# A change to a kernel

A Trainium2 kernel in raw Bass. Each change is traced through the code before it is run; then its result is given, and at the end why.

## The inputs

From the reference program:

~~~python
kernel_name = 'mk_hybrid_d2_jaxref_r8_e9b8e3'
~~~

The reference program's inputs, by name, type and shape:

~~~text
L0_attn_a_x: float32 [4, 1024, 128]
L0_attn_a_ln_gamma: float32 [128]
L0_attn_a_ln_beta: float32 [128]
L0_attn_a_W_up: float32 [128, 128]
L0_attn_a_b_up: float32 [128]
L0_attn_a_conv_w: float32 [64, 1, 3]
L0_attn_a_conv_b: float32 [64]
L0_attn_a_W_delta: float32 [64, 64]
L0_attn_a_b_delta: float32 [64]
L0_attn_a_W_B: float32 [64, 32]
L0_attn_a_W_C: float32 [64, 32]
L0_attn_a_A_log: float32 [64, 32]
L0_attn_a_D: float32 [64]
L0_attn_a_W_down: float32 [64, 128]
L0_attn_a_b_down: float32 [128]
L0_attn_b_W: float32 [128, 128]
L0_ffn_w_router: float32 [128]
L0_ffn_W_qkv: float32 [384, 128]
L0_ffn_W_out: float32 [128, 128]
L0_ffn_g1: float32 [128]
L0_ffn_g2: float32 [128]
L0_ffn_W1: float32 [341, 128]
L0_ffn_W2: float32 [341, 128]
L0_ffn_W3: float32 [128, 341]
L1_attn_a_WQ: float32 [128, 128]
L1_attn_a_WK: float32 [128, 128]
L1_attn_a_WV: float32 [128, 128]
L1_attn_a_WO: float32 [128, 128]
L1_attn_b_ln_g: float32 [128]
L1_attn_b_ln_b: float32 [128]
L1_attn_b_W_in: float32 [512, 128]
L1_attn_b_W_x: float32 [96, 256]
L1_attn_b_W_dt: float32 [256, 64]
L1_attn_b_b_dt: float32 [256]
L1_attn_b_W_out: float32 [128, 256]
L1_attn_b_conv_w: float32 [256, 1, 4]
L1_attn_b_conv_b: float32 [256]
L1_attn_b_A_log: float32 [256, 16]
L1_attn_b_D_param: float32 [256]
L1_attn_b_alpha: float32 [1]
L1_ffn_wqkv: float32 [2, 128, 1536]
L1_ffn_q_scale: float32 [2, 64]
L1_ffn_k_scale: float32 [2, 64]
L1_ffn_wo: float32 [2, 512, 128]
L1_ffn_ln_g: float32 [2, 128]
L1_ffn_ln_b: float32 [2, 128]
L1_ffn_w1: float32 [2, 128, 682]
L1_ffn_b1: float32 [2, 682]
L1_ffn_w2: float32 [2, 341, 128]
L1_ffn_b2: float32 [2, 128]
~~~

## The kernel

This version passes the check below. Parts that the changes do not touch are left out, as marked.

~~~python
from contextlib import ExitStack
import numpy as np
import concourse.bass as bass
from concourse import mybir
F32 = mybir.dt.float32
BF16 = mybir.dt.bfloat16
U32 = mybir.dt.uint32
ALU = mybir.AluOpType
ACT = mybir.ActivationFunctionType
AX_X = mybir.AxisListType.X
P = 128
D = 128
BATCH, SEQ = 4, 1024
TOK = BATCH * SEQ
TILES = TOK // P
TPB = SEQ // P
BANK = 512
MASKED = -1.0e30
STAGES = (1, 2, 3, 4, 5, 6, 7, 8)
class Count:
    def __init__(self, sem):
        self.sem, self.base = sem, 0
    def at(self, n):
        return self.base + n
# ... lines 25 to 28 left out
def layernorm(k, second_eps=None, pool_first=None, sp_first=None):
# ... lines 30 to 32 left out
    stats, moments, factor = (k.count(n) for n in ("ln_stats", "ln_moments", "ln_factor"))
    STEPS = 4 if second_eps is None else 9
    with ExitStack() as mem:
        def sb(name, shape):
            return mem.enter_context(nc.sbuf_tensor(k.name("ln_" + name), [P, TILES] + shape, F32))
        ST, MV = sb("stats", [6]), sb("moments", [2])
        VAR, RSTD, VAR2, RSTD2, LESS, SHIFT = (sb(n, []) for n in ("var", "rstd", "var2", "rstd2", "less", "shift"))
        block = mem.enter_context(nc.Block())
# ... lines 41 to 44 left out
        def of_act(t):
            return second_eps is None and t % 2 == 1
# ... lines 47 to 66 left out
        def _(sp):
            if sp_first:
                sp_first(sp)
        @block.scalar
        def _(act):
            for q in range(BATCH):
                act.wait_ge(factor.sem, factor.at(STEPS * (q + 1)))
                for t in tiles(q):
                    if second_eps is not None:
                        act.activation(k.ZZ[:, t, :], X[:, t, :], ACT.Identity, scale=RSTD2[:, t:t + 1], bias=SHIFT[:, t:t + 1])
                    elif of_act(t):
                        act.activation(k.Zpad[:, k.zindex(t), :], X[:, t, :], ACT.Identity, scale=RSTD[:, t:t + 1], bias=SHIFT[:, t:t + 1])
        @block.gpsimd
        def _(pool):
# ... lines 81 to 83 left out
            for q in range(BATCH):
# ... lines 85 to 90 left out
                if second_eps is not None:
# ... lines 92 to 96 left out
                    pool.tensor_scalar(row(VAR, q), row(VAR2, q), 1.0, second_eps, ALU.mult, ALU.add).then_inc(factor.sem, 1)
# ... lines 98 to 103 left out
                pool.tensor_tensor(row(SHIFT, q), row(LESS, q), row(RSTD if second_eps is None else RSTD2, q), ALU.mult).then_inc(factor.sem, 1)
# ... lines 105 to 107 left out
def scan(k, batches, halves_n, delta, du, parts, sel, a_col, fold, diag, u, out, gate, spare):
    nc = k.nc
    J, U = 16, 4
    LEAD = 5
    M = fold.shape[1]
    b_up, c_up, b_copied, decay_up, input_up, scanned, weighted, summed, y_taken = [
        k.count("scan_" + n) for n in ("b_up", "c_up", "b_copied", "decay_up", "input_up", "scanned", "weighted",
                                       "summed", "y_taken")]
    credited = (b_copied, input_up, scanned, weighted, summed, y_taken)
    for s in credited:
        s.passed(U)
    runs = [(b, hf) for b in range(batches) for hf in range(halves_n)]
    with ExitStack() as mem:
        ring = k.arena[4].rearrange("p (r s t) -> p r s t", r=2, t=SEQ)
        ring2 = k.arena6.rearrange("p (r s t) -> p r s t", r=3, t=SEQ)
# ... lines 123 to 127 left out
        block = mem.enter_context(nc.Block())
# ... lines 129 to 134 left out
        def steps(eng, body, begin=None):
            for o in range(len(runs)):
                if begin:
                    begin(o)
                with eng.Fori(0, J // U - 2) as jj:
                    for s in range(U):
                        body(o, jj * U + s, s)
                for j in range(J - 2 * U, J):
                    body(o, j, j % U)
        @block.sync
        def _(sp):
            for s in credited:
                sp.sem_inc(s.sem, U)
        @block.tensor
        def _(pe):
# ... lines 150 to 164 left out
            def body(o, j, s):
# ... lines 166 to 168 left out
                for c in range(2):
                    mm = pe.matmul(bank[6 + c][0:M, :], fold, weight[:, s % 2, c * BANK:(c + 1) * BANK], start=False,
# ... lines 171 to 180 left out
        def _(act):
# ... lines 182 to 186 left out
            def decay_of(o, j, s):
                b, hf = runs[o]
                act.wait_ge(scanned.sem, scanned.at(o * J + j - 1))
                act.activation(decay[:, s % 2], delta(b, hf), ACT.Exp, scale=a_col(hf, j)).then_inc(decay_up.sem, 1)
# ... lines 191 to 201 left out
        def _(pool):
            def body(o, j, s):
                i = o * J + j
                pool.wait_ge(b_copied.sem, b_copied.at(i + 1))
                pool.wait_ge(scanned.sem, scanned.at(i - 1))
                pool.tensor_tensor(inputs[:, s % 2], b_lane[:, s % 2], du(*runs[o]), ALU.mult).then_inc(input_up.sem, 1)
            steps(pool, body)
        @block.vector
        def _(dve):
            def scan_step(o, j, s):
# ... lines 212 to 214 left out
                dve.tensor_tensor_scan(state[s % U], decay[:, s % 2], inputs[:, s % 2], 0.0, ALU.mult, ALU.add).then_inc(
# ... lines 216 to 220 left out
            def body(o, j, s):
# ... lines 222 to 227 left out
                dve.tensor_tensor(weight[:, s % 2], state[s % U], two(2 + 2 * (s % 2)), ALU.mult).then_inc(weighted.sem, 1)
            scan_step(0, 0, 0)
            steps(dve, body, lambda o: take(o - 1) if o else None)
            take(len(runs) - 1)
    n = len(runs)
    for s in (b_up, c_up, b_copied, decay_up, input_up, scanned, weighted, summed):
        s.passed(n * J)
    y_taken.passed(n)
# ... lines 236 to 243 stand in the diff
    R = A[3][0:DI].rearrange("p (b t) -> p b t", b=BATCH)
    DELTA = A[1].rearrange("p (b t) -> p b t", b=BATCH)
    U = A[0].rearrange("p (b t) -> p b t", b=BATCH)
    DU = A[2].rearrange("p (b t) -> p b t", b=BATCH)
    TMP = A[4].rearrange("p (s t) -> p s t", t=SEQ)
    PARTS = A[5].bitcast(BF16).rearrange("p (m b t) -> p m b t", m=2, b=BATCH)
    NPART = 3 * NS
    bank, psum = k.bank, k.psum
    def two(first):
# ... lines 253 to 259 stand in the diff
                if b:
                    pe.wait_ge(normed.sem, normed.at(b))
                for j in range(TPB):
                    mm = pe.transpose(bank[j // 4][:, P * (j % 4):P * (j % 4 + 1)], k.ZZ[:, b * TPB + j, :], k.ident)
                mm.then_inc(turned.sem, 1)
                pe.wait_ge(normed.sem, normed.at(b + 1))
                if b:
                    pe.wait_ge(left.sem, left.at(b + 1))
                for c in range(2):
# ... lines 269 to 295 left out
        def _(act):
            for b in range(BATCH):
                act.wait_ge(right_up.sem, right_up.at(b + 1))
                act.activation(R[:, b, :], two(4)[0:DI, :], ACT.Silu, bias=w["b_right"]).then_inc(right.sem, 1)
                act.wait_ge(conv.sem, conv.at(KC * (b + 1)))
                act.activation(U[:, b, :], TMP[:, b % 2], ACT.Silu, bias=w["conv_b2"]).then_inc(u_up.sem, 1)
        @block.gpsimd
        def _(pool):
            bias = w["b_down_row"].unsqueeze(1).broadcast_to([P, TPB, D])
            for b in range(BATCH):
                pool.tensor_tensor(k.zpart(b), k.zpart(b), bias, ALU.add).then_inc(resid.sem, 1)
            for b in range(BATCH):
                pool.wait_ge(resid.sem, resid.at(b + 1))
                pool.tensor_tensor(k.xpart(b), k.xpart(b), k.zpart(b), ALU.add)
    names = ("d_up", "b_up", "c_up", "soft", "d_taken", "first", "rest", "mid", "parts", "delta")
# ... lines 311 to 316 stand in the diff
                if b:
                    pe.wait_ge(d_taken.sem, d_taken.at(b))
                    pe.wait_ge(soft.sem, soft.at(3 * b - 2))
                for c in range(2):
                    mm = pe.matmul(bank[c], w["delta2"], U[0:DI, b, c * BANK:(c + 1) * BANK], start=True, stop=True)
                mm.then_inc(d_up.sem, 1)
                for m in range(2):
                    if b:
                        pe.wait_ge(rest.sem, rest.at(2 * (b - 1) + m + 1))
                    for c in range(2):
                        mm = pe.matmul(bank[2 + 2 * m + c][0:NPART, :], w["bc3"][:, m, :], U[0:DI, b, c * BANK:(c + 1) * BANK],
# ... lines 328 to 330 left out
        def _(act):
            for b in range(BATCH):
# ... lines 333 to 338 left out
                act.activation(t, t, ACT.Exp, scale=-1.0).then_inc(soft.sem, 1)
                for m in range(2):
                    act.wait_ge(bc[m].sem, bc[m].at(b + 1))
                    act.activation(PARTS[0:NPART, m, b, :], two(2 + 2 * m)[0:NPART, :], ACT.Copy).then_inc(first.sem, 1)
                for m in range(2):
                    act.wait_ge(rest.sem, rest.at(2 * b + m + 1))
                    act.activation(PARTS[NS:2 * NS, m, b, :], TMP[NS:2 * NS, 2 + m, :], ACT.Copy)
                    act.activation(PARTS[2 * NS:NPART, m, b, :], TMP[2 * NS:NPART, 2 + m, :], ACT.Copy).then_inc(mid.sem, 1)
# ... lines 347 to 349 left out
        def _(dve):
            for b in range(BATCH):
                dve.wait_ge(soft.sem, soft.at(3 * b + 1))
                dve.tensor_scalar(DELTA[:, b, :], two(0), w["b_delta2"], 0.0, ALU.add, ALU.max).then_inc(d_taken.sem, 1)
                for m in range(2):
# ... lines 355 to 358 left out
                    dve.tensor_tensor(TMP[0:NPART, 2 + m, :], two(2 + 2 * m)[0:NPART, :], PARTS[0:NPART, m, b, :],
                                      ALU.subtract).then_inc(rest.sem, 1)
                for m in range(2):
                    dve.wait_ge(mid.sem, mid.at(2 * b + m + 1))
                    dve.tensor_tensor(PARTS[2 * NS:NPART, m, b, :], TMP[2 * NS:NPART, 2 + m, :],
                                      PARTS[2 * NS:NPART, m, b, :], ALU.subtract).then_inc(done.sem, 1)
                dve.wait_ge(d_taken.sem, d_taken.at(b + 1))
                dve.wait_ge(soft.sem, soft.at(3 * b + 3))
                dve.tensor_tensor(DELTA[:, b, :], DELTA[:, b, :], TMP[:, b % 2], ALU.add).then_inc(delta_up.sem, 1)
        @block.gpsimd
        def _(pool):
# ... lines 370 to 388 stand in the diff
    up, added = k.count("back_up"), k.count("back_added")
    with nc.Block() as block:
        @block.tensor
        def _(pe):
            for b in range(len(batches)):
                if b >= 2:
                    pe.wait_ge(added.sem, added.at(b - 1))
                for j in range(TPB):
                    o = k.bank[2 * (b % 2) + j // 4][:, P * (j % 4):P * (j % 4 + 1)]
                    t = (b * TPB + j) * P
                    for n, (src, wt) in enumerate(zip(sources, weights)):
                        mm = pe.matmul(o, src[:, t:t + P], wt, start=n == 0, stop=n == len(sources) - 1)
                mm.then_inc(up.sem, 1)
        @block.vector
        def _(dve):
            for b, seq in enumerate(batches):
                x = k.X[:, seq * TPB:(seq + 1) * TPB, :]
                y = k.psum[:, 2 * (b % 2) * BANK:(2 * (b % 2) + 2) * BANK].rearrange("p (j d) -> p j d", d=D)
                dve.wait_ge(up.sem, up.at(b + 1))
                if scale is None:
                    dve.tensor_tensor(x, x, y, ALU.add).then_inc(added.sem, 1)
                else:
                    dve.scalar_tensor_tensor(out=x, in0=y, scalar=scale, in1=x, op0=ALU.mult,
                                             op1=ALU.add).then_inc(added.sem, 1)
    for s in (up, added):
        s.passed(len(batches))
def mamba_large(k):
    nc, w, bank, psum = k.nc, k.w, k.bank, k.psum
    HV, KC, NS = 2, 4, 16
    RANK, GAP = 64, 32
    NPART = 3 * GAP
    PAIR = 2
    layernorm(k, second_eps=1e-5)
    FT = k.Zpad.rearrange("p t d -> p (t d)")[:, 0:TOK]
    turned, normed, resid = k.count("m7_turned"), k.count("m7_normed"), k.count("m7_residual")
    with nc.Block() as block:
        @block.gpsimd
        def _(pool):
            for b in range(BATCH):
                pool.tensor_tensor(k.xpart(b), k.xpart(b), k.zpart(b), ALU.add).then_inc(resid.sem, 1)
        @block.tensor
        def _(pe):
            for b in range(BATCH):
                for j in range(TPB):
                    mm = pe.transpose(bank[2 * b + j // 4][:, P * (j % 4):P * (j % 4 + 1)], k.ZZ[:, b * TPB + j, :], k.ident)
                mm.then_inc(turned.sem, 1)
        @block.vector
        def _(dve):
            for b in range(BATCH):
                dve.wait_ge(turned.sem, turned.at(b + 1))
                dve.wait_ge(resid.sem, resid.at(BATCH))
                dve.tensor_scalar(FT[:, b * SEQ:(b + 1) * SEQ], psum[:, 2 * b * BANK:(2 * b + 2) * BANK], w["ln7_g"], w["ln7_b"],
                                  ALU.mult, ALU.add).then_inc(normed.sem, 1)
    def quad(a):
        return a.rearrange("p (h b t) -> p h b t", h=HV, b=PAIR)
    U, DELTA, DU, R = (quad(k.arena[n]) for n in (0, 1, 2, 3))
    LEFT = k.arena_wide[:, 0:HV * PAIR * (SEQ + KC - 1)].rearrange("p (h b t) -> p h b t", h=HV, b=PAIR)
    TMP = quad(k.arena[4])
    REST = k.arena6.rearrange("p (s t) -> p s t", t=SEQ)
    PARTS = k.arena[5].bitcast(BF16)[:, 0:2 * PAIR * SEQ].rearrange("p (m b t) -> p m b t", m=2, b=PAIR)
    def two(first):
        return psum[:, first * BANK:(first + 2) * BANK]
    with ExitStack() as mem:
        selt = mem.enter_context(nc.sbuf_tensor("m7_sel", [NPART, NS * P], BF16))
        loaded = k.count("m7_sel_in")
        with nc.Block() as block:
            @block.sync
            def _(sp):
                sp.dma_start(selt[:, :], k.dram["c_sel7"]).then_inc(loaded.sem, 16)
                sp.wait_ge(loaded.sem, loaded.at(16))
        for pair in range(BATCH // PAIR):
            channels(k, pair, two, FT, LEFT, U, R, TMP, HV, KC, PAIR)
            deltas(k, two, U, DELTA, DU, TMP, REST, PARTS, HV, PAIR, RANK, GAP, NPART)
            scan(k, PAIR, HV, lambda b, hf: DELTA[:, hf, b, :], lambda b, hf: DU[:, hf, b, :],
                 lambda m, b, c: PARTS[0:NPART, m, b, c * BANK:(c + 1) * BANK],
                 lambda j: selt[:, bass.ds(j * P, P)], lambda hf, j: w["A7"][:, hf, bass.ds(j, 1)], k.ident,
                 lambda hf: w["D7"][:, hf, :], lambda b, hf, c: U[:, hf, b, c * BANK:(c + 1) * BANK],
                 lambda b, hf: R[:, hf, b, :], lambda b, hf: R[:, hf, b, :],
                 [k.arena[5][:, n * SEQ:(n + 1) * SEQ] for n in (2, 3)])
            project_back(k, [R[:, hf].rearrange("p b t -> p (b t)") for hf in range(HV)],
                         [w["w7_outT"][:, hf, :] for hf in range(HV)], range(pair * PAIR, (pair + 1) * PAIR), w["alpha"])
def channels(k, pair, two, FT, LEFT, U, R, TMP, HV, KC, PAIR):
    nc, w, bank = k.nc, k.w, k.bank
    left_up, right_up, left, right, conv = cs = [k.count("m7c_" + n) for n in ("left_up", "right_up", "left", "right", "conv")]
    with nc.Block() as block:
        @block.tensor
        def _(pe):
            for b in range(PAIR):
                for q in range(2 * HV):
                    n = b * HV + q % HV
                    if b:
                        done = left if q < HV else right
                        pe.wait_ge(done.sem, done.at((1 if q < HV else 0) + n - HV + 1))
                    for c in range(2):
                        at = (pair * PAIR + b) * SEQ + c * BANK
                        mm = pe.matmul(bank[2 * q + c], w["w7_inT"][:, q * P:(q + 1) * P], FT[:, at:at + BANK], start=True, stop=True)
                    mm.then_inc((left_up if q < HV else right_up).sem, 1)
        @block.vector
        def _(dve):
            dve.memset(LEFT[:, :, :, 0:KC - 1], 0.0).then_inc(left.sem, 1)
            for b in range(PAIR):
                for hf in range(HV):
                    n = b * HV + hf
                    dve.wait_ge(left_up.sem, left_up.at(n + 1))
                    dve.tensor_copy(LEFT[:, hf, b, KC - 1:], two(2 * hf)).then_inc(left.sem, 1)
                    dve.wait_ge(left.sem, left.at(n + 2))
                    acc, taps = TMP[:, hf, b, :], w["conv7_w"][:, hf, :]
                    dve.tensor_scalar(acc, LEFT[:, hf, b, 0:SEQ], taps[:, 0:1], None, ALU.mult).then_inc(conv.sem, 1)
                    for tap in range(1, KC):
                        dve.wait_ge(conv.sem, conv.at(KC * n + tap))
                        dve.scalar_tensor_tensor(out=acc, in0=LEFT[:, hf, b, tap:tap + SEQ], scalar=taps[:, tap:tap + 1],
                                                 in1=acc, op0=ALU.mult, op1=ALU.add).then_inc(conv.sem, 1)
        @block.scalar
        def _(act):
            for b in range(PAIR):
                for hf in range(HV):
                    act.wait_ge(right_up.sem, right_up.at(b * HV + hf + 1))
                    act.activation(R[:, hf, b, :], two(4 + 2 * hf), ACT.Silu).then_inc(right.sem, 1)
                for hf in range(HV):
                    act.wait_ge(conv.sem, conv.at(KC * (b * HV + hf + 1)))
                    act.activation(U[:, hf, b, :], TMP[:, hf, b, :], ACT.Silu, bias=w["conv7_b"][:, hf:hf + 1])
# ... lines 510 to 513 left out
def deltas(k, two, U, DELTA, DU, TMP, REST, PARTS, HV, PAIR, RANK, GAP, NPART):
    nc, w, bank = k.nc, k.w, k.bank
    names = ("t_up", "dt", "d_up", "b_up", "c_up", "size", "decay", "log", "d_taken", "first", "rest", "mid", "parts", "delta")
    t_up, dt_in, d_up, b_up, c_up, size, decay, log, d_taken, first, rest, mid, done, delta_up = [k.count("m7d_" + n) for n in names]
    bc = (b_up, c_up)
    DT = REST[0:RANK, 2:2 + PAIR, :]
    with nc.Block() as block:
        @block.tensor
        def _(pe):
            def part(b, m):
                if b:
                    pe.wait_ge(rest.sem, rest.at(2 * (b - 1) + m + 1))
                for c in range(2):
                    for hf in range(HV):
                        mm = pe.matmul(bank[2 + 2 * m + c][0:NPART, :], w["bc7"][:, m, hf, :],
                                       U[:, hf, b, c * BANK:(c + 1) * BANK], start=hf == 0, stop=hf == HV - 1)
                mm.then_inc(bc[m].sem, 1)
            for b in range(PAIR):
# ... lines 532 to 534 left out
                for c in range(2):
                    for hf in range(HV):
                        mm = pe.matmul(bank[c][0:RANK, :], w["w7_dtin"][:, hf, :], U[:, hf, b, c * BANK:(c + 1) * BANK],
# ... lines 538 to 551 left out
        def _(act):
            def first_part(b, m):
                act.wait_ge(bc[m].sem, bc[m].at(b + 1))
                act.activation(PARTS[0:NPART, m, b, :], two(2 + 2 * m)[0:NPART, :], ACT.Copy).then_inc(first.sem, 1)
            def second_part(b, m):
                act.wait_ge(rest.sem, rest.at(2 * b + m + 1))
                act.activation(PARTS[GAP:2 * GAP, m, b, :], REST[GAP:2 * GAP, m, :], ACT.Copy)
                act.activation(PARTS[2 * GAP:NPART, m, b, :], REST[2 * GAP:NPART, m, :], ACT.Copy).then_inc(mid.sem, 1)
            for b in range(PAIR):
# ... lines 561 to 564 left out
                for hf in range(HV):
                    act.wait_ge(size.sem, size.at(HV * b + hf + 1))
                    act.activation(TMP[:, hf, b, :], TMP[:, hf, b, :], ACT.Exp, scale=-1.0).then_inc(decay.sem, 1)
# ... lines 568 to 574 left out
        def _(dve):
# ... lines 576 to 578 left out
            def leave(b, m):
# ... lines 580 to 583 left out
                dve.tensor_tensor(REST[0:NPART, m, :], two(2 + 2 * m)[0:NPART, :], PARTS[0:NPART, m, b, :],
                                  ALU.subtract).then_inc(rest.sem, 1)
            def third_part(b, m):
                dve.wait_ge(mid.sem, mid.at(2 * b + m + 1))
                dve.tensor_tensor(PARTS[2 * GAP:NPART, m, b, :], REST[2 * GAP:NPART, m, :],
                                  PARTS[2 * GAP:NPART, m, b, :], ALU.subtract).then_inc(done.sem, 1)
            take_dt(0)
            for b in range(PAIR):
                leave(b, 0)
                for hf in range(HV):
                    n = HV * b + hf
                    dve.wait_ge(size.sem, size.at(n + 1))
                    dve.tensor_scalar(DELTA[:, hf, b, :], two(6 * hf), w["b7_dt"][:, hf:hf + 1], 0.0, ALU.add,
# ... lines 597 to 601 left out
                for hf in range(HV):
# ... lines 603 to 605 left out
                    dve.tensor_tensor(DELTA[:, hf, b, :], DELTA[:, hf, b, :], TMP[:, hf, b, :], ALU.add).then_inc(delta_up.sem, 1)
                third_part(b, 1)
        @block.gpsimd
        def _(pool):
            for b in range(PAIR):
                for hf in range(HV):
                    pool.wait_ge(delta_up.sem, delta_up.at(HV * b + hf + 1))
                    pool.tensor_tensor(DU[:, hf, b, :], DELTA[:, hf, b, :], U[:, hf, b, :], ALU.mult)
# ... lines 614 to 626 left out
def turn_stream(k, into, stride, lead):
    nc, bank = k.nc, k.bank
    turned, taken = k.count("turned"), k.count("turned_taken")
    with nc.Block() as block:
        @block.tensor
        def _(pe):
            for b in range(BATCH):
                for j in range(TPB):
                    mm = pe.transpose(bank[2 * b + j // 4][:, P * (j % 4):P * (j % 4 + 1)], k.Zpad[:, k.zindex(b * TPB + j), :], k.ident)
                mm.then_inc(turned.sem, 1)
        def take(eng, copy, b):
            eng.wait_ge(turned.sem, turned.at(b + 1))
            copy(into[:, b * stride + lead:b * stride + lead + SEQ], k.psum[:, 2 * b * BANK:(2 * b + 2) * BANK])
        @block.vector
        def _(dve):
            for b in range(0, BATCH, 2):
                take(dve, dve.tensor_copy, b)
        @block.scalar
        def _(act):
            for b in range(1, BATCH, 2):
                take(act, act.copy, b)
    turned.passed(BATCH)
def band_attention(k):
    nc, w, bank = k.nc, k.w, k.bank
    WIN, KEYS = 64, 256
    layernorm(k)
# ... lines 653 to 655 left out
    qw, q_up, scores, peak, probs, pt, pts, o_up, inverse, relu, added, cleared, resid = [k.count("band_" + n) for n in names]
    credited = (q_up, pts, relu, added, pt, o_up, inverse)
    with ExitStack() as mem:
        def sb(name, shape, dt=F32):
            return mem.enter_context(nc.sbuf_tensor("band_" + name, shape, dt))
        mask = sb("mask", [P, TPB, KEYS], BF16)
        PR, PT, Q, RO = (k.arena[3][:, at:at + 2 * n].rearrange("p (s t) -> p s t", s=2)
                         for at, n in ((0, 3 * P), (6 * P, 3 * P), (12 * P, P), (14 * P, D)))
        low, total, inv = (sb(n, [P, 2]) for n in ("low", "total", "inv"))
        with nc.Block() as block:
            @block.sync
            def _(sp):
                sp.dma_start(mask[:, :, :], k.dram["c_band"].rearrange("p (j c) -> p j c", j=TPB)).then_inc(cleared.sem, 16)
                for s in credited:
                    sp.sem_inc(s.sem, 2)
                sp.wait_ge(cleared.sem, cleared.at(16))
            @block.gpsimd
            def _(pool):
                pool.memset(PR, 0.0)
                pool.memset(ZT, 0.0)
# ... lines 676 to 687 left out
        with nc.Block() as block:
            @block.tensor
            def _(pe):
                def column(i):
                    return i * P + (i // TPB) * (2 * WIN)
                def query(i, s):
                    pe.wait_ge(q_up.sem, q_up.at(i - 1))
                    pe.matmul(bank[s][:, 0:P], w["W_band"], ZT[:, bass.ds(column(i) + WIN, P)], start=True,
                              stop=True).then_inc(qw.sem, 1)
                def score(i, s):
                    pe.wait_ge(q_up.sem, q_up.at(i + 1))
                    pe.matmul(bank[2 + s][:, 0:KEYS], Q[:, s, :], ZT[:, bass.ds(column(i), KEYS)], start=True, stop=False)
# ... lines 700 to 776 left out
            def _(pool):
                for b in range(BATCH):
                    add = pool.tensor_tensor(k.xpart(b), k.xpart(b), k.zpart(b), ALU.add)
                add.then_inc(resid.sem, 1)
def causal_attention(k):
    nc, w, bank = k.nc, k.w, k.bank
    HEADS, HD, STRIP = 16, 8, 32
    GROUPS, IN, PARTS = 4, 4, 3
    ROUNDS, SLOTS = BATCH * GROUPS, 4
# ... lines 786 to 790 left out
    PT = k.big[:, SLOTS * GROUP:(SLOTS + 2) * GROUP].rearrange("p (s h t) -> p s h t", s=2, h=IN)
# ... lines 792 to 802 left out
    layernorm(k, pool_first=clear)
# ... lines 804 to 810 left out
    loaded = [k.count(f"causal_loaded{s}") for s in range(SLOTS)]
    peaks_in = [k.count(f"causal_peaks_in{s}") for s in range(SLOTS)]
    with ExitStack() as mem:
        def sb(name, shape, dt=F32):
            return mem.enter_context(nc.sbuf_tensor("causal_" + name, shape, dt))
# ... lines 816 to 825 left out
        def load_round(sp, r, s):
            for m in range(2):
# ... lines 828 to 830 left out
                for a in range(PARTS):
                    for c in range(PARTS):
                        rows = slice((a * PARTS + c) * HD, (a * PARTS + c + 1) * HD)
                        sp.dma_start(QK[rows, s, m, :].rearrange("e (h t) -> e h t", h=IN), of_round[:, :, a if m else c, :]).then_inc(loaded[s].sem, 16)
        CH = [(c, m) for c in range(TOK // BANK) for m in range(2)]
        with nc.Block() as block:
            @block.sync
            def _(sp):
                for m in range(2):
                    sp.dma_start(mask[:, m, :], k.dram["c_causal"] if m == 0 else k.dram["c_causal_turned"]).then_inc(cleared.sem, 16)
                sp.dma_start(sums, k.dram["c_sums"]).then_inc(cleared.sem, 16)
                sp.wait_ge(vs_in.sem, vs_in.at(1))
                for hh in range(IN):
                    sp.dma_start(WS[STRIP * hh:STRIP * hh + HD, :, :],
                                 k.dram["L1_attn_a_WO"].rearrange("(g h e) d -> h e g d", g=GROUPS, h=IN)[hh]).then_inc(cleared.sem, 16)
                for s in range(SLOTS - 1):
                    sp.dma_start(QK[PEAK:PEAK + PARTS, s, 1, :], k.dram["c_ones"]).then_inc(cleared.sem, 16)
# ... lines 848 to 881 left out
            def _(pe):
                pe.wait_ge(vs_in.sem, vs_in.at(2))
                for i, (c, m) in enumerate(CH):
                    if i >= 4:
                        pe.wait_ge(left.sem, left.at(i - 3))
                    pe.matmul(bank[i % 4], WP[:, m, :], FT[:, c * BANK:(c + 1) * BANK], start=True, stop=True).then_inc(qk_up.sem, 1)
                    if m:
                        if c >= 4:
                            pe.wait_ge(v_in.sem, v_in.at(c - 3))
                        for j in range(4):
                            mm = pe.matmul(bank[4 + c % 4][:, j * P:(j + 1) * P], FT[:, c * BANK + j * P:c * BANK + (j + 1) * P], w["WV"],
                                           start=True, stop=True)
                        mm.then_inc(v_up.sem, 1)
            @block.scalar
            def _(act):
                def part_two(i):
                    c, m = CH[i]
                    act.wait_ge(left.sem, left.at(i + 1))
                    act.copy(parts[c // 2 % 2][:, m, 1, (c % 2) * BANK:][:, 0:BANK], REST[:, i % 2, :]).then_inc(second.sem, 1)
                for i, (c, m) in enumerate(CH):
                    act.wait_ge(qk_up.sem, qk_up.at(i + 1))
                    if c >= 4 and c % 2 == 0:
                        act.wait_ge(written[m][c // 2 - 2].sem, written[m][c // 2 - 2].at(16))
                    act.copy(parts[c // 2 % 2][:, m, 0, (c % 2) * BANK:][:, 0:BANK], bank[i % 4]).then_inc(first.sem, 1)
                    if i:
                        part_two(i - 1)
                part_two(len(CH) - 1)
            @block.vector
            def _(dve):
                for i, (c, m) in enumerate(CH):
                    dve.wait_ge(first.sem, first.at(i + 1))
                    if i >= 2:
                        dve.wait_ge(third.sem, third.at(i - 1))
                    dve.tensor_tensor(REST[:, i % 2, :], bank[i % 4], parts[c // 2 % 2][:, m, 0, (c % 2) * BANK:][:, 0:BANK],
                                      ALU.subtract).then_inc(left.sem, 1)
                    if m:
                        dve.wait_ge(v_up.sem, v_up.at(c + 1))
                        dve.tensor_copy(V.rearrange("p (b g) j c -> p b j g c", b=BATCH)[:, c // 2, 4 * (c % 2):4 * (c % 2) + 4, :, :],
                                        bank[4 + c % 4].rearrange("p (j g c) -> p j g c", j=4, g=GROUPS)).then_inc(v_in.sem, 1)
# ... lines 921 to 928 left out
        second_units, after = [], {}
# ... lines 930 to 957 left out
        for i, (_, heads, size) in enumerate(second_units):
# ... lines 959 to 971 left out
        with nc.Block() as block:
            @block.sync
            def _(sp):
# ... lines 975 to 992 left out
                def body(r, s, before, more, b, g):
# ... lines 994 to 997 left out
                    if not before:
                        sp.wait_ge(fed.sem, fed.at(1))
                        sp.dma_start(QK[PEAK:PEAK + PARTS, 3, 1, :], k.dram["c_ones"]).then_inc(loaded[3].sem, 16)
# ... lines 1001 to 1007 left out
            def _(pool):
                def split_maxima(r, n, s, count):
                    pool.wait_ge(s1_free.sem, s1_free.at(n + 1))
                    if count is not None:
                        pool.wait_ge(*count)
# ... lines 1013 to 1029 left out
                def body(r, s, before, more, b, g):
# ... lines 1031 to 1033 left out
                    if before and (not isinstance(r, int) or r + 3 < ROUNDS):
# ... lines 1035 to 1037 left out
                        pool.memset(QK[PEAK:PEAK + PARTS, (s + 3) % SLOTS, 0, :], 0.0).then_inc(zeroed.sem, 1)
# ... lines 1039 to 1041 left out
                    if more:
                        turn = b + 1 + (1 if s == 0 and before else 0)
                        split_maxima(r + 1, start + steps.index(("turn", 0)), s, (peaks_in[s].sem, peaks_in[s].at(turn * 16 * PARTS)))
                rounds(pool, body)
            @block.tensor
            def _(pe):
# ... lines 1048 to 1112 left out
                def feed(r, s, fill):
                    pe.wait_ge(loaded[s].sem, loaded[s].at(16 * (fill * 2 * PARTS * PARTS + (s == 3))))
# ... lines 1115 to 1122 left out
                def body(r, s, before, more, b, g):
# ... lines 1124 to 1126 left out
                    pe.wait_ge(peaks_in[s].sem, peaks_in[s].at(fill * 16 * PARTS))
# ... lines 1128 to 1148 left out
            def _(act):
# ... lines 1150 to 1154 left out
                def body(r, s, before, more, b, g):
                    for i, (kt, heads, size) in enumerate(second_units):
# ... lines 1157 to 1160 left out
                        if size > BANK:
                            place, into = k.psum[:, base + kt * P:base + 2 * BANK], PT[:, kt % 2, heads[0], kt * P:SEQ]
                        else:
                            stride = 2 * BANK // len(heads) if size > P else P
                            place = k.psum[:, base:base + len(heads) * stride].rearrange("p (h t) -> p h t", t=stride)[:, :, stride - size:]
                            into = PT[:, kt % 2, heads[0]:heads[0] + len(heads), kt * P:SEQ]
                        act.activation(into, place, ACT.Exp, scale=SCALE).then_inc(probs.sem, 1)
# ... lines 1168 to 1212 left out
    layernorm(k, sp_first=lambda sp: local_tables(k, sp))
# ... lines 1214 to 1218 left out
        def _(dve):
            for b in range(0, BATCH, 2):
                dve.tensor_tensor(k.xpart(b), k.xpart(b), k.zpart(b), ALU.add)
        @block.gpsimd
        def _(pool):
            for b in range(1, BATCH, 2):
                pool.tensor_tensor(k.xpart(b), k.xpart(b), k.zpart(b), ALU.add)
def local_tables(k, sp):
    d, loaded = k.dram, k.count("local_tables")
# ... lines 1228 to 1230 left out
    sp.dma_start(base, d["c_rope"].rearrange("p (j a m d) -> p j a m d", j=TPB, a=2, m=2)).then_inc(loaded.sem, 16)
    sp.dma_start(mask, d["c_local"].rearrange("p (m c) -> p m c", m=2)).then_inc(loaded.sem, 16)
    for depth in range(2):
        for m, name in enumerate(("q_scale", "k_scale")):
            row = d["L1_ffn_" + name][depth]
            sp.dma_start(scales[depth][:, 0, m, :], row.partition_broadcast(P)).then_inc(loaded.sem, 16)
            sp.dma_start(scales[depth][:, 1, m, 0:half], row[half:HD].partition_broadcast(P)).then_inc(loaded.sem, 16)
            sp.dma_start(scales[depth][:, 1, m, half:HD], row[0:half].partition_broadcast(P)).then_inc(loaded.sem, 16)
    sp.wait_ge(loaded.sem, loaded.at(16 * 14))
# ... lines 1240 to 1244 left out
def local_attention(k, depth):
# ... lines 1246 to 1249 left out
    A = k.arena
# ... lines 1251 to 1273 left out
    PT = cut(5, 0, 0, (HEADS, 2, P))
# ... lines 1275 to 1283 left out
        def _(sp):
            for s in credited:
                sp.sem_inc(s.sem, CREDIT)
        @block.vector
        def _(dve):
            scales = SC.rearrange("p m a d -> p (m a) d")
            for j in range(TPB):
                dve.tensor_tensor(TABLE[:, j].rearrange("p m a d -> p (m a) d"), BASE[:, j].rearrange("p m a d -> p (m a) d"),
                                  scales, ALU.mult)
            if depth == 0:
                dve.memset(KT[:, 0, :, 0:WIN], 0.0)
                dve.memset(k.Zpad[:, 0:TILES + BATCH + 1:TPB + 1, :], 0.0)
        @block.gpsimd
        def _(pool):
            if depth == 0:
                pool.memset(PR[:, :, :, 0:WIN], 0.0)
                pool.memset(QT, 0.0)
                pool.memset(V[:, RING - 1, :], 0.0)
# ... lines 1302 to 1316 left out
    with nc.Block() as block:
# ... lines 1318 to 1545 left out
        def _(pool):
            def fetch(i, s):
# ... lines 1548 to 1550 left out
                pool.tensor_copy(ZS[:, s, :], flat[:, bass.ds(k.zindex(i) * D - 64, KEYS)]).then_inc(zs_in.sem, 1)
# ... lines 1552 to 1582 left out
def load_layer(k, sp, depth, loaded):
# ... lines 1584 to 1600 left out
    for into, source in pairs:
        sp.dma_start(into, source).then_inc(loaded.sem, 16)
def gated_units(k, depth):
# ... lines 1604 to 1610 left out
    A = k.arena
# ... lines 1612 to 1637 left out
        def _(sp):
            for s in credited:
                sp.sem_inc(s.sem, CREDIT)
# ... lines 1641 to 1745 left out
        def _(pool):
            with pool.Fori(0, UNITS // 2) as v:
                for s in range(2):
                    u = v * 2 + s
                    pool.wait_ge(moments.sem, moments.at(u + 1))
                    pool.sem_inc(held.sem, 1)
                    pool.tensor_scalar(VAR[:, s, :], MV[:, s, :, 1], 1.0, EPS, ALU.mult, ALU.add).then_inc(rstd.sem, 1)
                    pool.wait_ge(rstd.sem, rstd.at(2 * u + 1))
                    pool.tensor_tensor(RSTD[:, s, :], VAR[:, s, :], k.minus_half[:, 0:UNIT], ALU.pow).then_inc(rstd.sem, 1)
# ... lines 1755 to 1759 left out
def routed_ffn(k):
# ... lines 1761 to 1770 left out
    A = k.arena
    layernorm(k)
# ... lines 1773 to 1780 left out
    PT = A[5][0:CAP, :].rearrange("p (b c r) -> p b c r", b=BATCH, c=HEADS // 2)
    at = [0]
    def place(*shape):
        n = int(np.prod(shape))
        names = "abcd"[:len(shape)]
        flat = k.arena6[:, at[0]:at[0] + n]
# ... lines 1787 to 1799 left out
    names = ("loaded", "resid", "routed", "score", "rank", "idx", "idx_up", "idxT", "hotr", "hott_up", "hott", "picked", "xs", "ss",
             "rs", "h", "h_up", "ht", "qk_up", "qk", "v_up", "v", "qb", "s_up", "soft", "exp", "e", "pt_up", "pt", "pv", "o", "ot_up",
             "ot", "xa_up", "xa", "up", "sil", "prod", "down", "y", "spread", "added")
    c = {n: k.count("route_" + n) for n in names}
    def inc(ins, name):
        return ins.then_inc(c[name].sem, 16 if name == "loaded" else 1)
# ... lines 1806 to 1808 left out
    with nc.Block() as block:
        @block.sync
        def _(sp):
            d = k.dram
            sp.dma_start(IOTA, d["c_iota"].partition_broadcast(P)).then_inc(c["loaded"].sem, 16)
            sp.dma_start(MASK, d["c_ranks"]).then_inc(c["loaded"].sem, 16)
            sp.dma_start(HEADMASK, d["c_heads"]).then_inc(c["loaded"].sem, 16)
            wait(sp, "loaded", 48)
        @block.gpsimd
        def _(pool):
            for b in range(BATCH):
                inc(pool.tensor_tensor(k.xpart(b), k.xpart(b), k.zpart(b), ALU.add), "resid")
            for n in range(2):
                wait(pool, "ss", T * (n + 1))
                inc(pool.tensor_scalar(MS[:, n, :], SS[:, n, :], 1.0 / D, EPS, ALU.mult, ALU.add), "rs")
                wait(pool, "rs", 2 * n + 1)
                inc(pool.tensor_tensor(RS[:, n, :], MS[:, n, :], k.minus_half[:, 0:T], ALU.pow), "rs")
# ... lines 1826 to 1909 left out
        def _(act):
# ... lines 1911 to 1924 left out
            for b in range(BATCH):
                wait(act, "soft", 2 * b + 2)
                e = E[:, b].rearrange("p c t -> p (c t)")
                inc(act.activation(e, e, ACT.Exp, scale=SCALE), "exp")
# ... lines 1929 to 1941 left out
        def _(dve):
            wait(dve, "score", 1)
            wait(dve, "loaded", 48)
# ... lines 1945 to 2016 left out
    for n, total in (("loaded", 48), ("resid", BATCH), ("routed", 1), ("score", 1), ("rank", 3 * CAP // TOP), ("idx", 2 + 2 * BATCH),
# ... lines 2018 to 2024 left out
def load(k):
    nc, d, w = k.nc, k.dram, k.w
    loads = []
    def keep(name, shape, *pairs, dt=F32):
        t = k.mem.enter_context(nc.sbuf_tensor("w_" + name, list(shape), dt))
        w[name] = t[tuple(slice(None) for _ in shape)]
        for into, source in pairs:
            loads.append((w[name] if into is None else t[into], source))
# ... lines 2033 to 2037 left out
    x = k.dram["L0_attn_a_x"].rearrange("b s d -> (b s) d").rearrange("(t p) d -> p t d", p=P)
    for b in range(BATCH):
        loads.append((k.X[:, b * TPB:(b + 1) * TPB, :], x[:, b * TPB:(b + 1) * TPB, :]))
# ... lines 2041 to 2056 left out
    keep("bc3", (64, 2, 96), *[((slice(None), m, slice(32 * r, 32 * r + 32)), d[a + n]) for m, n in enumerate(("W_B", "W_C"))
                               for r in range(3)])
    al = d[a + "A_log"].rearrange("d (n j) -> n d j", n=2)
    keep("A1", (P, 16), ((slice(0, 64),), al[0]), ((slice(64, 128),), al[1]))
    keep("D1col", (64, 1), (None, col(d[a + "D"])))
    keep("D1", (P, 64))
    keep("fold", (P, 64), (None, d["c_fold"]))
    keep("W_down", (64, P), (None, d[a + "W_down"]))
# ... lines 2065 to 2070 stand in the diff
    loaded = k.count("loaded")
    with nc.Block() as block:
        @block.sync
        def _(sp):
            for into, source in loads[:FIRST]:
                sp.dma_start(into, source).then_inc(loaded.sem, 16)
            sp.wait_ge(loaded.sem, loaded.at(16 * FIRST))
        @block.vector
        def _(dve):
# ... lines 2080 to 2119 stand in the diff
    stored = k.count("stored")
    out = k.out.rearrange("b s d -> (b s) d").rearrange("(t p) d -> p t d", p=P)
    with k.nc.Block() as block:
        @block.sync
        def _(sp):
            for b in range(BATCH):
                part = slice(b * TPB, (b + 1) * TPB)
                sp.dma_start(out[:, part, :], k.X[:, part, :]).then_inc(stored.sem, 16)
            sp.wait_ge(stored.sem, 16 * BATCH)
def halves(n, size):
    return [(i, min(size, n - i)) for i in range(0, n, size)]
# ... lines 2131 to 2137 stand in the diff
        place = natural[0:r, at[0]:at[0] + c]
        at[0] += c
        loads.append((place, source))
        turn.append((place, pairs or None))
        return len(turn) - 1
    def into(n, *pairs):
        turn[n] = (turn[n][0], pairs)
    full = slice(None)
    if {2, 4} & set(STAGES):
        f = "L0_ffn_"
        keep("qkvT", (P, 3 * D))
        for i, r in halves(3 * D, P):
            into(turned(d[f + "W_qkv"][i:i + r, :]), (w["qkvT"][:, i:i + r], full))
        keep("f_outT", (P, D))
        into(turned(d[f + "W_out"]), (w["f_outT"], full))
        DFF = d[f + "W1"].shape[0]
        keep("f_upT", (P, 2, DFF))
        for m, name in enumerate(("W1", "W2")):
            for i, r in halves(DFF, P):
                into(turned(d[f + name][i:i + r, :]), (w["f_upT"][:, m, i:i + r], full))
        keep("f_downT", (P, 3, D))
        for n, (i, r) in enumerate(halves(DFF, P)):
            into(turned(d[f + "W3"][:, i:i + r]), (w["f_downT"][0:r, n, :], full))
# ... lines 2161 to 2164 left out
    if 3 in STAGES:
        keep("W_band", (P, P), (None, d["L0_attn_b_W"]))
    if 5 in STAGES:
        for n in "QKVO":
            keep("W" + n, (P, P), (None, d["L1_attn_a_W" + n]))
    if 7 in STAGES:
        f = "L1_attn_b_"
        keep("w7_inT", (P, 4 * P))
        for i, r in halves(4 * P, P):
            into(turned(d[f + "W_in"][i:i + r, :]), (w["w7_inT"][:, i:i + r], full))
# ... lines 2175 to 2177 left out
        for hf in range(2):
            into(turned(d[f + "W_x"][:, hf * P:(hf + 1) * P]), (w["w7_dtin"][:, hf, :], slice(0, 64)),
                 *[(w["bc7"][:, m, hf, 32 * r:32 * r + 16], slice(64 + 16 * m, 80 + 16 * m)) for m in range(2) for r in range(3)])
            into(turned(d[f + "W_out"][:, hf * P:(hf + 1) * P]), (w["w7_outT"][:, hf, :], full))
        keep("w7_dtT", (64, 2 * P))
        for i, r in halves(2 * P, P):
            into(turned(d[f + "W_dt"][i:i + r, :]), (w["w7_dtT"][:, i:i + r], full))
# ... lines 2185 to 2191 left out
        keep("A7", (P, 2, 16), (None, d[f + "A_log"].rearrange("(h p) n -> p h n", h=2)))
# ... lines 2193 to 2195 left out
    if {6, 8} & set(STAGES):
        HID = d["L1_ffn_w2"].shape[1]
        k.layers = [{}, {}]
        k.layers_in = Count(k.mem.enter_context(k.nc.semaphore("layers_in")))
# ... lines 2200 to 2206 left out
def turn_weights(k):
    nc, w = k.nc, k.w
    up, out, clear = k.count("turn_up"), k.count("turn_out"), k.count("turn_clear")
    if not k.turn:
        return
    with nc.Block() as block:
        @block.tensor
        def _(pe):
            for n, (place, _) in enumerate(k.turn):
                r, c = place.shape
                if n >= 8:
                    pe.wait_ge(out.sem, out.at(n - 7))
                pe.transpose(k.bank[n % 8][0:c, 0:r], place, k.ident[0:r, 0:r]).then_inc(up.sem, 1)
# ... lines 2220 to 2279 left out
def build(nc, dram, out):
    k = Core()
    k.nc, k.dram, k.out, k.w = nc, dram, out, {}
    counts, free = {}, []
    with ExitStack() as mem:
        k.mem = mem
        def count(name):
            if name not in counts:
                sem = free.pop() if free else mem.enter_context(nc.semaphore(name))
                counts[name] = Count(sem)
            return counts[name]
        def end_stage():
            with nc.Block() as block:
                @block.sync
                def _(sp):
                    for c in counts.values():
                        sp.sem_clear(c.sem)
# ... lines 2297 to 2302 left out
        k.count, k.name = count, name
        X = mem.enter_context(nc.sbuf_tensor("X", [P, TILES, D], F32))
        Zpad = mem.enter_context(nc.sbuf_tensor("Z", [P, TILES + BATCH + 1, D], F32))
        k.X, k.Zpad = X, Zpad[:, :, :]
        k.zindex = lambda i: i + i // TPB + 1
        k.zpart = lambda b: k.Zpad[:, b * (TPB + 1) + 1:(b + 1) * (TPB + 1), :]
        k.xpart = lambda b: k.X[:, b * TPB:(b + 1) * TPB, :]
        big = mem.enter_context(nc.sbuf_tensor("arena", [P, 6 * TOK + 16], F32))
        k.big = big
        k.arena = [big[:, (i * TOK + (16 if i > 2 else 0)):][:, 0:TOK] for i in range(6)]
        k.arena_wide = big[:, 2 * TOK:3 * TOK + 16]
        k.arena6 = mem.enter_context(nc.sbuf_tensor("arena6", [P, 6 * SEQ], F32))[:, :]
        k.ZZ = k.arena[0].rearrange("p (t d) -> p t d", d=D)
        psum = mem.enter_context(nc.psum_tensor("psum", [P, 8 * BANK], F32))
# ... lines 2317 to 2321 left out
        for s in STAGES:
# ... lines 2323 to 2327 left out
def constants():
# ... lines 2329 to 2336 left out
    c["c_sel1"] = bf16((row[:, None, None] == lane[None]).reshape(96, 16 * P))
    more_constants(c, f32, bf16, eye)
    return c
def kernel(**inputs):
# ... lines 2341 to 2345 left out
    arrays, dram = {}, {}
    for source in (inputs, constants()):
        for name, value in source.items():
            a = _np.ascontiguousarray(value)
            arrays["in_" + name] = a
            dram[name] = nc.dram_tensor("in_" + name, a.shape, _mybir.dt.from_np(a.dtype), kind="ExternalInput").ap()
            if a.dtype == _np.uint16:
                dram[name] = dram[name].bitcast(_mybir.dt.bfloat16)
    out = nc.dram_tensor("out_x", (BATCH, SEQ, D), _mybir.dt.float32, kind="ExternalOutput").ap()
    build(nc, dram, out)
    r = _run(nc, [arrays], core_ids=[0])
    return r.results[0]["out_x"]
~~~

## The check

Each version is built for the chip and then run in the instruction-level simulator with its race detector on. The run must end, and the outputs must be finite and agree with the reference within bounds. A version can fail by a data race, a semaphore race, a deadlock, NaN or inf, wrong values, a read of memory that it has not written, or a refusal by the build. The simulator fills memory that was never written with NaN and refuses most reads of bytes that still belong to an earlier tile. The race detector takes semaphore waits and drains, with what follows from them, as order. Queue order serves between TensorE's matmuls and transposes, except in the row-tile case below; on another engine it does not order a compute instruction's write after an earlier compute instruction's read, whatever the distance. It also counts as data races, when nothing orders them, two engines on one PSUM bank and 32-partition quadrant, reads included; two matmuls from different row tiles of one tiling mode into one bank and quadrant; and two Pool instructions in which different Q7 cores both read or both write the same 16 partitions, the cores being counted from each operand's start partition. A wait on an engine's compute instruction covers its earlier compute instructions. Most reads of SBUF or PSUM bytes last written under another tensor's name are refused, padding included.

## Change 1, to the kernel above

~~~diff
--- before.py
+++ after.py
@@ -236,8 +236,8 @@
 def mamba_small(k):
     nc, w = k.nc, k.w
     DI, NS, KC = 64, 32, 3
-    layernorm(k, second_eps=1e-5, sp_first=k.load_rest)
-    loaded_weights(k)
+    layernorm(k, second_eps=1e-5, sp_first=k.load_first)
+    first_weights(k)
     A = k.arena
     FT = A[1]
     LEFT = k.arena_wide[:, 0:BATCH * (SEQ + KC - 1)].rearrange("p (b t) -> p b t", b=BATCH)
@@ -253,7 +253,15 @@
         return psum[:, first * BANK:(first + 2) * BANK]
     names = ("turned", "normed", "left_up", "right_up", "left", "right", "conv", "u", "residual")
     turned, normed, left_up, right_up, left, right, conv, u_up, resid = cs = [k.count("m1_" + n) for n in names]
+    mem = ExitStack()
+    selt = mem.enter_context(nc.sbuf_tensor("m1_sel", [NPART, 16 * P], BF16))
+    loaded, later = k.count("m1_sel_in"), k.count("later")
     with nc.Block() as block:
+        @block.sync
+        def _(sp):
+            sp.dma_start(selt[:, :], k.dram["c_sel1"]).then_inc(loaded.sem, 16)
+            k.load_later(sp, later)
+            sp.wait_ge(loaded.sem, loaded.at(16))
         @block.tensor
         def _(pe):
             for b in range(BATCH):
@@ -311,6 +319,9 @@
     d_up, b_up, c_up, soft, d_taken, first, rest, mid, done, delta_up = [k.count("m1p_" + n) for n in names]
     bc = (b_up, c_up)
     with nc.Block() as block:
+        @block.sync
+        def _(sp):
+            sp.wait_ge(later.sem, later.at(k.later_loads))
         @block.tensor
         def _(pe):
             for b in range(BATCH):
@@ -370,19 +381,13 @@
             for b in range(BATCH):
                 pool.wait_ge(delta_up.sem, delta_up.at(b + 1))
                 pool.tensor_tensor(DU[:, b, :], DELTA[:, b, :], U[:, b, :], ALU.mult)
-    with ExitStack() as mem:
-        selt = mem.enter_context(nc.sbuf_tensor("m1_sel", [NPART, 16 * P], BF16))
-        loaded = k.count("m1_sel_in")
-        with nc.Block() as block:
-            @block.sync
-            def _(sp):
-                sp.dma_start(selt[:, :], k.dram["c_sel1"]).then_inc(loaded.sem, 16)
-                sp.wait_ge(loaded.sem, loaded.at(16))
-        scan(k, BATCH, 1, lambda b, hf: DELTA[:, b, :], lambda b, hf: DU[:, b, :],
-             lambda m, b, c: PARTS[0:NPART, m, b, c * BANK:(c + 1) * BANK],
-             lambda j: selt[:, bass.ds(j * P, P)], lambda hf, j: w["A1"][:, bass.ds(j, 1)], w["fold"], lambda hf: w["D1"],
-             lambda b, hf, c: U[:, b, c * BANK:(c + 1) * BANK], lambda b, hf: R[:, b, :], lambda b, hf: R[:, b, :],
-             [k.zpart(b).rearrange("p j d -> p (j d)") for b in range(2)])
+    later_weights(k)
+    scan(k, BATCH, 1, lambda b, hf: DELTA[:, b, :], lambda b, hf: DU[:, b, :],
+         lambda m, b, c: PARTS[0:NPART, m, b, c * BANK:(c + 1) * BANK],
+         lambda j: selt[:, bass.ds(j * P, P)], lambda hf, j: w["A1"][:, bass.ds(j, 1)], w["fold"], lambda hf: w["D1"],
+         lambda b, hf, c: U[:, b, c * BANK:(c + 1) * BANK], lambda b, hf: R[:, b, :], lambda b, hf: R[:, b, :],
+         [k.zpart(b).rearrange("p j d -> p (j d)") for b in range(2)])
+    mem.close()
     project_back(k, [R.rearrange("p b t -> p (b t)")], [w["W_down"]])
 def project_back(k, sources, weights, batches=range(BATCH), scale=None):
     nc = k.nc
@@ -2065,6 +2070,7 @@
     keep("b_down_row", (P, P), (None, d[a + "b_down"].partition_broadcast(P)))
     keep("minus_half", (P, TILES))
     k.minus_half = w["minus_half"]
+    LATER = len(loads)
     keep_later(k, keep, loads, col)
     FIRST = BATCH + 1
     assert loads[FIRST - 1][0] is w["ident"]
@@ -2080,40 +2086,52 @@
             dve.memset(w["minus_half"], -0.5)
             dve.memset(k.Zpad[:, 0:TILES + BATCH + 1:TPB + 1, :], 0.0)
     loaded.passed(16 * FIRST)
-    def load_rest(sp):
-        for into, source in loads[FIRST:]:
+    def load_first(sp):
+        for into, source in loads[FIRST:LATER]:
             sp.dma_start(into, source).then_inc(loaded.sem, 16)
+        sp.wait_ge(loaded.sem, loaded.at(16 * (LATER - FIRST)))
+    def load_later(sp, later):
+        for into, source in loads[LATER:]:
+            sp.dma_start(into, source).then_inc(later.sem, 16)
         if {6, 8} & set(STAGES):
             for depth in range(2):
                 load_layer(k, sp, depth, k.layers_in)
-        sp.wait_ge(loaded.sem, loaded.at(16 * len(loads[FIRST:])))
-    if 1 in STAGES:
-        k.load_rest = load_rest
-    else:
+    k.load_first, k.load_later, k.later_loads = load_first, load_later, 16 * (len(loads) - LATER)
+    if 1 not in STAGES:
+        later = k.count("later")
         with nc.Block() as block:
             @block.sync
             def _(sp):
-                load_rest(sp)
-        loaded_weights(k)
-def loaded_weights(k):
+                load_first(sp)
+                load_later(sp, later)
+                sp.wait_ge(later.sem, later.at(k.later_loads))
+        later_weights(k)
+def first_weights(k):
     nc, w = k.nc, k.w
     a_exp = k.count("a_exp")
     with nc.Block() as block:
         @block.scalar
         def _(act):
             act.activation(w["A1"], w["A1"], ACT.Exp).then_inc(a_exp.sem, 1)
-            if 7 in STAGES:
-                act.activation(w["A7"], w["A7"], ACT.Exp).then_inc(a_exp.sem, 1)
         @block.vector
         def _(dve):
             dve.memset(w["D1"][64:P, :], 0.0)
             dve.tensor_scalar(w["D1"][0:64, :], k.ident[0:64, 0:64], w["D1col"], None, ALU.mult)
             dve.wait_ge(a_exp.sem, a_exp.at(1))
             dve.tensor_scalar(w["A1"], w["A1"], -1.0, None, ALU.mult)
-            if 7 in STAGES:
+def later_weights(k):
+    nc, w = k.nc, k.w
+    if 7 in STAGES:
+        a_exp = k.count("a7_exp")
+        with nc.Block() as block:
+            @block.scalar
+            def _(act):
+                act.activation(w["A7"], w["A7"], ACT.Exp).then_inc(a_exp.sem, 1)
+            @block.vector
+            def _(dve):
                 for hf in range(2):
                     dve.tensor_scalar(w["D7"][:, hf, :], k.ident, w["D7col"][:, hf:hf + 1], None, ALU.mult)
-                dve.wait_ge(a_exp.sem, a_exp.at(2))
+                dve.wait_ge(a_exp.sem, a_exp.at(1))
                 dve.tensor_scalar(w["A7"], w["A7"], -1.0, None, ALU.mult)
     turn_weights(k)
 def store(k):
@@ -2131,7 +2149,7 @@
 def keep_later(k, keep, loads, col):
     d, w = k.dram, k.w
     k.turn = turn = []
-    natural = k.arena[1]
+    natural = k.arena6
     at = [0]
     def turned(source, *pairs):
         r, c = source.shape
~~~

### Trace

1. Hunks, in the diff's order.
- Start of `mamba_small`: `sp_first=k.load_first` replaces `k.load_rest`; `first_weights(k)` replaces `loaded_weights(k)`.
- Channel block: `selt` ([96, 2048] BF16) is allocated earlier. Counts `m1_sel_in` and `later` are taken, and a `@block.sync` body loads `c_sel1`, calls `load_later` and waits for `c_sel1`.
- Delta block: a `@block.sync` body waits for `later.at(k.later_loads)`.
- Tail: the sel block is gone, `later_weights(k)` runs before `scan`, and `mem.close()` follows it.
- `load`: `LATER = len(loads)` is taken before `keep_later`.
- `load_rest` is split in two, and `loaded_weights` becomes `first_weights` (A1, D1) and `later_weights` (A7, D7, `turn_weights`).
- `natural` moves from `k.arena[1]` to `k.arena6`.

2. Partition of the list. `loads[:FIRST]` holds indices 0 to 4 and goes out in `load`; the assertion `loads[FIRST - 1][0] is w["ident"]` is unchanged. `load_first` takes `loads[FIRST:LATER]`, and `load_later` takes `loads[LATER:]`. The three slices cover the list once. `k.later_loads = 16 * (len(loads) - LATER)` is computed after `keep_later` has appended everything. The `load_layer` DMAs increment `k.layers_in`, not `later`, so they add nothing to that total.

3. The `loaded` semaphore of `load`. After the first 5 loads, `loaded.passed(16 * FIRST)` runs. `load_first` then issues n = LATER − 5 DMAs and waits `loaded.at(16 * n)`, the full total. No partial threshold is used, so the Trainium skill's DMA warning, that completions of one in-flight transfer can fill another's count, does not bite. The wait is on SP inside layernorm's block, and `first_weights` opens a later block.

4. Does `first_weights` read something now loaded late? It reads `w["A1"]`, `w["D1col"]` and `k.ident`. `keep("A1", ...)` and `keep("D1col", ...)` precede `LATER`, and ident is load 4. The DVE waits for `a_exp.at(1)`, met by the one remaining ACT increment, before rewriting A1. `D1[64:P]` and `D1[0:64]` are disjoint.

5. Do the channel and delta blocks read late weights? The printed readers are of `k.ident` (load 4), `b_down_row`, `b_right`, `conv_b2`, `delta2`, `bc3` and `b_delta2`. `bc3` and `b_down_row` are visibly kept before `LATER`. The keeps in lines 2041 to 2056 are left out, but `keep_later` prints only names for stages 2 to 8 (`qkvT`, `f_*`, `W_band`, `WQ`, `w7_*`, `A7`). The scan and the projection read `A1`, `D1`, `fold` and `W_down`, all early. Nothing printed crosses over.

6. Staging space. `natural` was 4096 columns and is now 6 × 1024 = 6144. Every `place` is a column slice from `at[0]`, so the same running total fits with more room. `k.arena6` is set in `build` right after `k.arena`, which `keep_later` already indexed at that point (`natural.arena[1]` in the old form), and `channels` of stage 1 uses the same object. `k.arena6` is a two-dimensional view, as `k.arena[1]` was.

7. Correction to step 6: the old line reads `k.arena[1]`, and the object concerned is the view of tensor `arena6`; the size argument stands. `load` only has to be called after both `k.arena` and `k.arena6` are set. The call to `load` is in left-out lines; between those two assignments the printed lines leave no room for it.

8. Who touches arena6 while the later DMAs are in flight? They start in the channel block and end at the delta block's SP wait. In stage 1, `FT = A[1]`, `LEFT` lies in `arena_wide`, `U = A[0]`, `DU = A[2]`, `R = A[3]`, `TMP = A[4]` and `PARTS = A[5]`. All are in the tensor `arena`; none is `arena6`. Had `natural` stayed at `A[1]`, FT would have overwritten it; the move removes that overlap. The next toucher is `ring2` in `scan`, after `later_weights`.

9. Wait for `later`. First trip: SP issues `c_sel1`, then all later loads, then the layer loads, and waits only `loaded.at(16)` on `m1_sel_in`. One DMA feeds that count, so 16 means its data has landed. The block may close with later DMAs running. In the delta block SP waits `16 * (len(loads) - LATER)`, every increment there is. `later_weights` opens after that block, with the same SP-wait-then-block-end order by which `load_first` hands A1 to ACT. Could the semaphore be cleared while increments are due? `end_stage` clears `later`, but only after the stage, and by then the whole total was awaited. `layers_in` is outside `counts` and so is not cleared.

10. Deadlock: the SP waits depend on DMAs alone, no engine waits on SP inside either block, and DMAs do not wait on semaphores. No cycle arises.

11. `selt`. It is written before the channel block's end, `scan` reads it, and `mem.close()` comes after `scan`. It is 4096 B per partition. The former peak, scan with `selt`, is the same. In the two earlier blocks layernorm's tensors are freed, as its `ExitStack` ends. The bytes may formerly have been layernorm's; the DMA writes partitions 0 to 95 in full under the name `m1_sel`, which are all that a [96, 2048] tensor has. Blocks of layernorm and `first_weights` lie between. No refusal of a foreign name follows.

12. `later_weights`. ACT exponentiates A7 and increments `a7_exp` to 1. The DVE writes D7 from `k.ident` and `D7col`, then waits `at(1)` and negates A7. The count is a new name with base 0 and one user. D7 and A7 are distinct tensors. Legal operands, as the same instructions were before.

13. `turn_weights` in its new place. PE writes `k.bank[n % 8][0:c, 0:r]` with `n >= 8` guarded by `out.at(n - 7)`: n = 8 waits for 1, the copy of turn 0. Were banks 0 to 7 still in use? Delta matmuls are in 0 to 5; `d_taken`, `first` and `rest` reads end with that block. Does `scan` inherit bits? It accumulates into banks 6 and 7 with `start=False` for the fold; the opening matmul is in lines 150 to 164, left out. `turn_weights` came before `scan` in the old order too, and the delta and channel matmuls, which stood between them there, wrote only banks 0 to 5, so nothing printed makes this order special. The copy bodies, lines 2220 onward, are left out too; only a scratch use of `arena` there could clobber U, DU or DELTA, and no printed line shows one.

14. After turning, `ring2` overwrites arena6 in `scan`, in a later block than the transposes that read it; the copies go from PSUM. Stages 2 to 8 find their weights ready at the end of stage 1.

15. Weighing: no fault was found on any printed line. The riskiest new access is the set of later DMAs into `arena6` running through two blocks. It is closed by `sp.wait_ge(later.sem, later.at(k.later_loads))` and by none of the printed buffers of those two blocks lying in `arena6`. The residual risk is the unseen body of `turn_weights`. The forecast is that the version will pass.

Verdict before the run: it passes the check (chance of passing: 88 in 100).

### Result

The version passed the check.

## Why change 1 passed

A near version failed with a data race:

~~~text
RaceCondition: Single-core race (core 0)
WRITE(arena) without proper synchronization with prior op WRITE(arena) that updates later to 16, but this WRITE only waited on later >= 0. The prior op is SDMA packets on HWDGE queue of SP (qSPDynamicHW) engines 0,1,2,3,4,5,6,7,8,9,10,11,12,13,14,15 (#35 on engine 0).
Prior Instruction I-364 :  SP DMACopy out=[dt.float32@arena_set+4096:[[24592, 128], [1, 128]]] in=[dt.float32@in_L0_ffn_W_qkv_set:[[128, 128], [1, 128]]] queue=qSPDynamicHW mode=Copy oob_is_err=True cce_op=AluOpType.bypass single_packet=False ant_dge_precooked=True  update:S[later]+=16
[cut]
~~~

From that version to this one:

~~~diff
--- before.py
+++ after.py
@@ -382,4 +382,5 @@
                 pool.wait_ge(delta_up.sem, delta_up.at(b + 1))
                 pool.tensor_tensor(DU[:, b, :], DELTA[:, b, :], U[:, b, :], ALU.mult)
+    later_weights(k)
     scan(k, BATCH, 1, lambda b, hf: DELTA[:, b, :], lambda b, hf: DU[:, b, :],
          lambda m, b, c: PARTS[0:NPART, m, b, c * BANK:(c + 1) * BANK],
@@ -389,5 +390,4 @@
     mem.close()
     project_back(k, [R.rearrange("p b t -> p (b t)")], [w["W_down"]])
-    later_weights(k)
 def project_back(k, sources, weights, batches=range(BATCH), scale=None):
     nc = k.nc
@@ -2150,5 +2150,5 @@
     d, w = k.dram, k.w
     k.turn = turn = []
-    natural = k.arena[1]
+    natural = k.arena6
     at = [0]
     def turned(source, *pairs):
~~~

The riskiest place is the staging area: the later DMAs are issued in the channel block and awaited only in the delta block, at `sp.wait_ge(later.sem, later.at(k.later_loads))`. Meanwhile stage 1 writes `FT = A[1]` and then `DELTA = A[1]`, and neither writer waits on `later`.

The line that keeps this right is `natural = k.arena6`. No printed buffer of stage 1 before `scan` lies in that tensor.

The near version had `natural = k.arena[1]`. Its message names an SP DMA from `in_L0_ffn_W_qkv` to `arena_set+4096`, the first column of `arena[1]`, and a later WRITE(arena) that waited only on `later >= 0`. The second op is cut; it is likely the DVE write of FT.

The rule comes from the message and from the DMA page: data is known landed once the completion semaphore has its full count, so a write to the same bytes is safe behind that wait; in the near version the write waited only on `later >= 0`.

The moved call matters too. `scan` takes its `ring2` from `arena6`, so `later_weights(k)` now stands before it, and `turn_weights` transposes the staged matrices first. Left after `project_back`, it would have read them after `scan` had had the tensor; that mix was not run.

In the kernel before the change, `k.load_rest` waited for its `loaded` DMAs inside layernorm and `loaded_weights(k)` turned them before FT was written.

On a chip. No chip run of this version is shown, and a pass in the simulator leaves that open.

The trace in hindsight. The forecast was right, and step 8 decided it: stage 1's printed buffers before `scan` keep clear of `arena6`, where the staging lies, and at `A[1]` FT would have collided, as the near version's message shows. Step 9 added the full count of `later`.

Step 6 is false in "`channels` of stage 1 uses the same object": `channels` belongs to `mamba_large`, stage 7, and never takes `arena6`; in stage 1 the printed user is `scan`, through `ring2`. Step 6 also quotes "`natural.arena[1]`"; the old line is `natural = k.arena[1]`.

The other numbers recount correctly: 5 first loads, 6144 columns, 4096 B for `selt`, delta banks 0 to 5.

Steps 5 and 13 rested partly on left-out lines; the pass settles both doubts for the simulator.

Step 14 is too wide in "Stages 2 to 8 find their weights ready at the end of stage 1": the `load_layer` DMAs count on `k.layers_in`, which no printed line of stage 1 awaits, so the layer weights of stages 6 and 8 need a wait of their own, which no printed line shows.

To carry over. When a load is moved to overlap with compute, list every buffer read or written between its issue and its full-count wait, and check that its destination shares bytes with none of them. Then check that whatever consumes the staged data runs before that area is next reused.
